# A change to a kernel

A Trainium2 kernel in Tile. Each change is traced through the code before it is run; then its result is given, and at the end why.

## The inputs

From the reference program:

~~~python
kernel_name = 'mk_macaron_d1_jaxref_r8_b4f904'
~~~

The reference program's inputs, by name, type and shape:

~~~text
L0_attn_u: float32 [8, 512, 128]
L0_attn_WA: float32 [128, 128]
L0_attn_WB: float32 [128, 128]
L0_attn_WAf: float32 [128, 128]
L0_attn_WBf: float32 [128, 128]
L0_attn_w1: float32 [1, 128]
L0_attn_w2: float32 [1, 128]
L0_attn_b: float32 [1]
L0_attn_Wc: float32 [1, 128]
L0_ffn_centroids: float32 [64, 128]
L0_ffn_expert_biases: float32 [64]
L0_ffn_Ws_up: float32 [128, 64]
L0_ffn_Ws_down: float32 [64, 128]
L0_ffn_W_up: float32 [64, 128, 64]
L0_ffn_W_down: float32 [64, 64, 128]
~~~

## The kernel

This version passes the check below.

~~~python
from contextlib import ExitStack
import concourse.bass as bass
import concourse.tile as tile
from concourse import mybir
from concourse.masks import make_identity
from concourse._compat import with_exitstack
F32 = mybir.dt.float32
AF = mybir.ActivationFunctionType
ALU = mybir.AluOpType
AX = mybir.AxisListType
P = 128
EPS_LN = 1e-5
EPS_W = 1e-8
LOWEST = -3.4028234663852886e38
GROUP = 4
SCALE_LAG = 16
DOWN_LAG = 19
CW_BUFS = 4
@with_exitstack
def macaron_kernel(
    ctx: ExitStack,
    tc: tile.TileContext,
    x: bass.AP,
    wb: bass.AP,
    wbf: bass.AP,
    w1: bass.AP,
    w2: bass.AP,
    b: bass.AP,
    centroids: bass.AP,
    expert_biases: bass.AP,
    ws_up: bass.AP,
    ws_down: bass.AP,
    w_up: bass.AP,
    w_down: bass.AP,
    out: bass.AP,
):
    nc = tc.nc
    B, T, D = x.shape
    E, _, F = w_up.shape
    NT = T // P
    NP = E // 2
    NG = NP // GROUP
    D1 = D + 1
    assert D == P and 2 * F == P and NP % GROUP == 0
    const = ctx.enter_context(tc.tile_pool(name="const", bufs=1))
    resid = ctx.enter_context(tc.tile_pool(name="resid", bufs=1))
    norm = ctx.enter_context(tc.tile_pool(name="norm", bufs=2))
    route = ctx.enter_context(tc.tile_pool(name="route", bufs=2))
    small = ctx.enter_context(tc.tile_pool(name="small", bufs=4))
    cwp = ctx.enter_context(tc.tile_pool(name="cwp", bufs=CW_BUFS))
    hid = ctx.enter_context(tc.tile_pool(name="hid", bufs=DOWN_LAG + 3))
    dram = ctx.enter_context(tc.tile_pool(name="dram", bufs=2, space=bass.MemoryType.DRAM))
    ps_up = ctx.enter_context(tc.tile_pool(name="ps_up", bufs=4, space=bass.MemoryType.PSUM))
    ps_y = ctx.enter_context(tc.tile_pool(name="ps_y", bufs=2, space=bass.MemoryType.PSUM))
    ps_m = ctx.enter_context(tc.tile_pool(name="ps_m", bufs=2, space=bass.MemoryType.PSUM))
    ctx.enter_context(tc.manual_schedule())
    xs = [
        resid.tile([P, NT, D], F32, tag=f"x{s}", name=f"x{s}") for s in range(B)
    ]
    ident = const.tile([P, P], F32, name="ident")
    make_identity(nc, ident)
    minus_half = const.tile([P, NT], F32, name="minus_half")
    nc.gpsimd.memset(minus_half, -0.5)
    first = const.tile([P, P], F32, name="first")
    last = const.tile([P, P], F32, name="last")
    nc.gpsimd.memset(first, 0.0)
    nc.gpsimd.memset(last, 0.0)
    nc.gpsimd.tensor_copy(first[:, 0:1], ident[:, 0:1])
    nc.gpsimd.tensor_copy(last[:, P - 1 : P], ident[:, P - 1 : P])
    warm = const.tile([P, 1], F32, name="warm")
    nc.scalar.activation(warm, ident[:, 0:1], AF.Silu)
    def load_x(s):
        nc.sync.dma_start(out=xs[s], in_=x[s].rearrange("(n p) d -> p n d", p=P))
    wup = const.tile([P, E, F], F32, name="wup")
    wdn = const.tile([P, NP, D], F32, name="wdn")
    wsup = const.tile([P, F], F32, name="wsup")
    wsdn = const.tile([F, D], F32, name="wsdn")
    cent = const.tile([E, D], F32, name="cent")
    bias_bc = const.tile([P, E], F32, name="bias_bc")
    wb_sb = const.tile([D, D], F32, name="wb_sb")
    wbf_sb = const.tile([D, D], F32, name="wbf_sb")
    w12 = const.tile([P, 2, D], F32, name="w12")
    w12c = const.tile([D, 2], F32, name="w12c")
    b_bc = const.tile([P, 1], F32, name="b_bc")
    def load_up(e0, e1):
        nc.sync.dma_start(
            out=wup[:, e0:e1, :], in_=w_up[e0:e1].rearrange("e d f -> d e f")
        )
    def load_down(e0, e1):
        nc.sync.dma_start(
            out=wdn[:, e0 // 2 : e1 // 2, :],
            in_=w_down[e0:e1].rearrange("(q two) f d -> (two f) q d", two=2),
        )
    load_x(0)
    nc.sync.dma_start(out=cent, in_=centroids)
    nc.sync.dma_start(out=wsup, in_=ws_up)
    load_up(0, E // 8)
    nc.sync.dma_start(out=bias_bc, in_=expert_biases.partition_broadcast(P))
    load_up(E // 8, E // 4)
    load_up(E // 4, E // 2)
    load_up(E // 2, E)
    nc.sync.dma_start(out=wsdn, in_=ws_down)
    load_down(0, E // 4)
    load_x(1)
    for e0 in range(E // 4, E, E // 4):
        load_down(e0, e0 + E // 4)
    for s in range(2, B):
        load_x(s)
    nc.sync.dma_start(out=wb_sb, in_=wb)
    nc.sync.dma_start(out=wbf_sb, in_=wbf)
    nc.sync.dma_start(out=w12[:, 0, :], in_=w1[0].partition_broadcast(P))
    nc.sync.dma_start(out=w12[:, 1, :], in_=w2[0].partition_broadcast(P))
    with nc.allow_non_contiguous_dma(reason="two columns, once"):
        nc.sync.dma_start(out=w12c[:, 0:1], in_=w1.rearrange("o d -> d o"))
        nc.sync.dma_start(out=w12c[:, 1:2], in_=w2.rearrange("o d -> d o"))
    nc.sync.dma_start(out=b_bc, in_=b.partition_broadcast(P))
    def transposed(dst, src, rows):
        ps = ps_m.tile([P, 512], F32, tag="m", name="turn_ps")
        nc.tensor.transpose(ps[:, :rows], src, ident[:rows, :rows])
        nc.scalar.copy(dst, ps[:, :rows])
    cent_t = const.tile([P, E], F32, name="cent_t")
    transposed(cent_t, cent, E)
    mix_b = const.tile([P, D1], F32, name="mix_b")
    mix_bf = const.tile([P, D1], F32, name="mix_bf")
    half_b = const.tile([P, 1], F32, name="half_b")
    def make_mix():
        for k, (dst, src) in enumerate(((mix_b, wb_sb), (mix_bf, wbf_sb))):
            transposed(dst[:, :D], src, D)
            ps = ps_m.tile([P, 512], F32, tag="m", name="gate_ps")
            nc.tensor.matmul(
                ps[:, 0:1], lhsT=src, rhs=w12c[:, k : k + 1], start=True, stop=True
            )
            nc.scalar.copy(dst[:, D:D1], ps[:, 0:1])
            yield
        nc.scalar.mul(half_b, b_bc, 0.5)
    def stats(src, name):
        st = small.tile([P, NT, nc.vector.BN_STATS_DIM], F32, tag="st", name=f"st_{name}")
        mv = small.tile([P, NT, nc.vector.BN_AGGR_DIM], F32, tag="mv", name=f"mv_{name}")
        for j in range(NT):
            nc.vector.bn_stats(st[:, j, :], src[:, j, :])
        for j in range(NT):
            nc.vector.bn_aggr(mv[:, j, :], st[:, j, :])
        rstd = small.tile([P, NT], F32, tag="rstd", name=f"rstd_{name}")
        nc.gpsimd.tensor_scalar(rstd, mv[:, :, 1], EPS_LN, None, ALU.add)
        nc.gpsimd.tensor_tensor(rstd, rstd, minus_half, ALU.pow)
        return mv, rstd
    def normed(src, mv, rstd, width, name):
        u = norm.tile([P, NT, width], F32, tag=f"u{width}", name=f"u_{name}")
        for j in range(NT):
            nc.vector.tensor_scalar(
                u[:, j, :D],
                src[:, j, :],
                mv[:, j, 0:1],
                rstd[:, j : j + 1],
                ALU.subtract,
                ALU.mult,
            )
        return u
    def turned(src, name):
        ps = ps_m.tile([P, 512], F32, tag="m", name=f"ps_{name}")
        for j in range(NT):
            nc.tensor.transpose(ps[:, j * P : (j + 1) * P], src[:, j, :D], ident)
        return ps
    def mix(s):
        xt = xs[s]
        mv, rstd = stats(xt, f"mix{s}")
        yield
        u = normed(xt, mv, rstd, D1, f"mix{s}")
        for k, j in ((0, 0), (1, NT - 1)):
            ew = norm.tile([P, D], F32, tag="ew", name=f"ew{s}_{k}")
            nc.vector.tensor_tensor(ew, u[:, j, :D], w12[:, k, :], ALU.mult)
            nc.vector.tensor_reduce(u[:, j, D:D1], ew, AX.X, ALU.add)
        yield
        yield
        ps = turned(u, f"mixt{s}")
        ut = norm.tile([P, T + 1], F32, tag="mixt", name=f"mixt{s}")
        nc.gpsimd.memset(ut[:, 0:1], 0.0)
        nc.gpsimd.memset(ut[:, T : T + 1], 0.0)
        nc.scalar.copy(ut[:, 1:T], ps[:, 1:T])
        yield
        yield
        gam = small.tile([P, NT], F32, tag="gam", name=f"gam{s}")
        halves = []
        for half in range(NT // 2):
            pfb = ps_m.tile([P, 2, D1], F32, tag="m", name=f"pfb{s}_{half}")
            halves.append(pfb)
            for k in range(2):
                j = 2 * half + k
                edge = j == 0
                if edge:
                    nc.tensor.matmul(
                        pfb[:, k, :], lhsT=first, rhs=u[:, j, :], start=True, stop=False
                    )
                nc.tensor.matmul(
                    pfb[:, k, :],
                    lhsT=ut[:, j * P : (j + 1) * P],
                    rhs=mix_b,
                    start=not edge,
                    stop=False,
                )
                edge = j == NT - 1
                nc.tensor.matmul(
                    pfb[:, k, :],
                    lhsT=ut[:, j * P + 1 : (j + 1) * P + 1],
                    rhs=mix_bf,
                    start=False,
                    stop=not edge,
                )
                if edge:
                    nc.tensor.matmul(
                        pfb[:, k, :], lhsT=last, rhs=u[:, j, :], start=False, stop=True
                    )
            nc.scalar.activation(
                gam[:, 2 * half : 2 * half + 2],
                pfb[:, :, D],
                AF.Tanh,
                bias=half_b,
                scale=0.5,
            )
            yield
        sg = small.tile([P, NT], F32, tag="sg", name=f"sg{s}")
        nc.vector.tensor_scalar(sg, gam, 0.5, 0.5, ALU.mult, ALU.add)
        rest = small.tile([P, NT], F32, tag="rest", name=f"rest{s}")
        nc.vector.tensor_scalar(rest, gam, -0.5, 0.5, ALU.mult, ALU.add)
        for j in range(NT):
            nc.vector.scalar_tensor_tensor(
                xt[:, j, :],
                halves[j // 2][:, j % 2, :D],
                sg[:, j : j + 1],
                xt[:, j, :],
                ALU.mult,
                ALU.add,
            )
        yield
        for j in range(NT):
            nc.vector.scalar_tensor_tensor(
                xt[:, j, :], u[:, j, :D], rest[:, j : j + 1], xt[:, j, :], ALU.mult, ALU.add
            )
        yield
    items = [(layer, s) for layer in range(2) for s in range(B)]
    uts = {}
    cw_ts = {}
    cw_tiles = {}
    def load_cw(g):
        i, q = divmod(g, NG)
        t = cwp.tile([P, GROUP, T], F32, tag="cw", name=f"cw{g}")
        rows = cw_ts[i][2 * GROUP * q : 2 * GROUP * (q + 1), :].rearrange(
            "(g two) t -> two g t", two=2
        )
        for e in range(2):
            nc.sync.dma_start(
                out=t[e * F : (e + 1) * F, :, :], in_=rows[e].partition_broadcast(F)
            )
        cw_tiles[g] = t
    def prep(i):
        layer, s = items[i]
        if layer == 1:
            yield from mix(s)
        mv, rstd = stats(xs[s], f"f{i}")
        yield
        u = normed(xs[s], mv, rstd, D, f"f{i}")
        yield
        yield
        ps = turned(u, f"ft{i}")
        ut = norm.tile([P, T], F32, tag="ut", name=f"ut{i}")
        nc.scalar.copy(ut, ps)
        uts[i] = ut
        yield
        pa = ps_m.tile([P, NT, E], F32, tag="m", name=f"pa{i}")
        for j in range(NT):
            nc.tensor.matmul(
                pa[:, j, :], lhsT=ut[:, j * P : (j + 1) * P], rhs=cent_t, start=True, stop=True
            )
        yield
        biased = route.tile([P, NT, E], F32, tag="biased", name=f"biased{i}")
        nc.vector.tensor_tensor(
            biased, pa, bias_bc.unsqueeze(1).to_broadcast([P, NT, E]), ALU.add
        )
        sig = route.tile([P, NT, E], F32, tag="rsig", name=f"rsig{i}")
        nc.scalar.activation(sig, pa, AF.Sigmoid)
        top = route.tile([P, NT, 8], F32, tag="top", name=f"top{i}")
        left = route.tile([P, NT, E], F32, tag="left", name=f"left{i}")
        for j in range(NT):
            nc.vector.max(top[:, j, :], biased[:, j, :])
        yield
        for j in range(NT):
            nc.vector.match_replace(left[:, j, :], top[:, j, :], biased[:, j, :], LOWEST)
        yield
        cw = route.tile([P, NT, E], F32, tag="cw", name=f"cwtok{i}")
        nc.vector.tensor_tensor(left, left, biased, ALU.not_equal)
        nc.vector.tensor_tensor(cw, sig, left, ALU.mult)
        yield
        tot = small.tile([P, NT], F32, tag="tot", name=f"tot{i}")
        nc.vector.tensor_reduce(tot, cw, AX.X, ALU.add)
        nc.vector.tensor_scalar(tot, tot, EPS_W, None, ALU.add)
        inv = small.tile([P, NT], F32, tag="inv", name=f"inv{i}")
        nc.vector.reciprocal(inv, tot)
        nc.vector.tensor_tensor(
            cw, cw, inv.unsqueeze(2).to_broadcast([P, NT, E]), ALU.mult
        )
        yield
        yield
        pc = ps_m.tile([P, 512], F32, tag="m", name=f"pc{i}")
        for j in range(NT):
            nc.tensor.transpose(pc[:E, j * P : (j + 1) * P], cw[:, j, :], ident)
        cw_sb = route.tile([E, T], F32, tag="cw_sb", name=f"cw_sb{i}")
        nc.scalar.copy(cw_sb, pc[:E, :])
        cw_t = dram.tile([E, T], F32, tag="cw_t", name=f"cw_t{i}")
        nc.sync.dma_start(out=cw_t, in_=cw_sb)
        cw_ts[i] = cw_t
    def finish(i, yt):
        layer, s = items[i]
        po = ps_m.tile([P, NT, D], F32, tag="m", name=f"po{i}")
        for j in range(NT):
            nc.tensor.transpose(po[:, j, :], yt[:, j * P : (j + 1) * P], ident)
        nc.vector.tensor_tensor(xs[s], po, xs[s], ALU.add)
        if layer == 1:
            nc.sync.dma_start(out=out[s].rearrange("(n p) d -> p n d", p=P), in_=xs[s])
    NB = NP + 1
    hs = {}
    ys = {}
    later = {}
    def up(n):
        i, blk = divmod(n, NB)
        rows = F if blk == 0 else P
        ph = ps_up.tile([P, T], F32, tag="ph", name=f"ph{n}")
        if blk == 0:
            w = wsup
        else:
            pair = blk - 1
            w = wup[:, 2 * pair : 2 * pair + 2, :].rearrange("d e f -> d (e f)")
        nc.tensor.matmul(ph[:rows, :], lhsT=w, rhs=uts[i], start=True, stop=True)
        h = hid.tile([P, T], F32, tag="h", name=f"h{n}")
        nc.scalar.activation(h[:rows, :], ph[:rows, :], AF.Silu)
        hs[n] = h
    def scale(n):
        i, blk = divmod(n, NB)
        if blk == 0:
            return
        q, g = divmod(blk - 1, GROUP)
        group = i * NG + q
        h = hs[n]
        nc.vector.tensor_tensor(h, h, cw_tiles[group][:, g, :], ALU.mult)
        if g == GROUP - 1:
            cw_tiles.pop(group)
            if group + CW_BUFS < len(items) * NG:
                load_cw(group + CW_BUFS)
    def down(n):
        i, blk = divmod(n, NB)
        if blk == 0:
            ys[i] = ps_y.tile([P, T], F32, tag="y", name=f"y{i}")
            w, h = wsdn, hs.pop(n)[:F, :]
        else:
            w, h = wdn[:, blk - 1, :], hs.pop(n)
        nc.tensor.matmul(ys[i], lhsT=w, rhs=h, start=blk == 0, stop=blk == NB - 1)
        if blk == NB - 1:
            yt = norm.tile([P, T], F32, tag="yt", name=f"yt{i}")
            nc.scalar.mul(yt, ys.pop(i), 0.5)
            later[n + 2] = lambda: finish(i, yt)
    total = len(items) * NB
    coming = prep(0)
    while 0 not in uts:
        next(coming)
    mixing = make_mix()
    for n in range(total + DOWN_LAG):
        i, blk = divmod(n, NB)
        if n < total:
            if blk == 0 and i > 0:
                for _ in coming or ():
                    pass
            if i > 0 and blk == 1 or i == 0 and blk == SCALE_LAG - 2:
                for _ in coming or ():
                    pass
                if i == 0:
                    for g in range(CW_BUFS):
                        load_cw(g)
                coming = prep(i + 1) if i + 1 < len(items) else None
            up(n)
        if 0 <= n - SCALE_LAG < total:
            scale(n - SCALE_LAG)
        if n >= DOWN_LAG:
            down(n - DOWN_LAG)
        if n - DOWN_LAG in later:
            later.pop(n - DOWN_LAG)()
        if coming is not None and n < total:
            next(coming, None)
        if i == 1 and n < total:
            next(mixing, None)
    for k in sorted(later):
        later[k]()
_INS = [
    "L0_attn_u",
    "L0_attn_WB",
    "L0_attn_WBf",
    "L0_attn_w1",
    "L0_attn_w2",
    "L0_attn_b",
    "L0_ffn_centroids",
    "L0_ffn_expert_biases",
    "L0_ffn_Ws_up",
    "L0_ffn_Ws_down",
    "L0_ffn_W_up",
    "L0_ffn_W_down",
]
_OUTS = [((8, 512, 128), "float32")]
def kernel(**inputs):
    import numpy as _np
    import concourse.bacc as _bacc
    import concourse.tile as _tile
    from concourse import mybir as _mybir
    from concourse.bass_utils import run_bass_kernel_spmd as _run
    nc = _bacc.Bacc("TRN2", target_bir_lowering=False, num_devices=1)
    arrays, args = {}, []
    for name in _INS:
        a = _np.ascontiguousarray(inputs[name])
        arrays[f"in_{name}_dram"] = a
        args.append(nc.dram_tensor(f"in_{name}_dram", a.shape, _mybir.dt.from_np(a.dtype), kind="ExternalInput").ap())
    for i, (shape, dtype) in enumerate(_OUTS):
        dt = _mybir.dt.from_np(_np.dtype(dtype))
        args.append(nc.dram_tensor(f"out_{i}_dram", shape, dt, kind="ExternalOutput").ap())
    with _tile.TileContext(nc) as tc:
        macaron_kernel(tc, *args)
    r = _run(nc, [arrays], core_ids=[0])
    return r.results[0]["out_0_dram"]
~~~

## The check

Each version is built for the chip and then run in the instruction-level simulator with its race detector on. The run must end, and the outputs must be finite and agree with the reference within bounds. A version can fail by a data race, a semaphore race, a deadlock, NaN or inf, wrong values, a read of memory that it has not written, or a refusal by the build. The simulator fills memory that was never written with NaN and refuses most reads of bytes that still belong to an earlier tile. Tile gives a tile its slot at its first write; tiles of one tag take their slots in the order in which the code first writes them, while other ready work may be reordered; a deadlock over slots is found when the kernel is built.

## Change 1, to the kernel above

~~~diff
--- before.py
+++ after.py
@@ -13,9 +13,11 @@
 EPS_W = 1e-8
 LOWEST = -3.4028234663852886e38
 GROUP = 4
-SCALE_LAG = 16
-DOWN_LAG = 19
+SCALE_LAG = 22
+DOWN_LAG = 25
 CW_BUFS = 4
+FIRST = 14
+SHARED = (8, 16)
 @with_exitstack
 def macaron_kernel(
     ctx: ExitStack,
@@ -40,8 +42,9 @@
     NT = T // P
     NP = E // 2
     NG = NP // GROUP
-    D1 = D + 1
-    assert D == P and 2 * F == P and NP % GROUP == 0
+    H = T // 2
+    NH = NT // 2
+    assert D == P and 2 * F == P and E == F and NT == 4 and NP % GROUP == 0
     const = ctx.enter_context(tc.tile_pool(name="const", bufs=1))
     resid = ctx.enter_context(tc.tile_pool(name="resid", bufs=1))
     norm = ctx.enter_context(tc.tile_pool(name="norm", bufs=2))
@@ -61,20 +64,14 @@
     make_identity(nc, ident)
     minus_half = const.tile([P, NT], F32, name="minus_half")
     nc.gpsimd.memset(minus_half, -0.5)
-    first = const.tile([P, P], F32, name="first")
-    last = const.tile([P, P], F32, name="last")
-    nc.gpsimd.memset(first, 0.0)
-    nc.gpsimd.memset(last, 0.0)
-    nc.gpsimd.tensor_copy(first[:, 0:1], ident[:, 0:1])
-    nc.gpsimd.tensor_copy(last[:, P - 1 : P], ident[:, P - 1 : P])
     warm = const.tile([P, 1], F32, name="warm")
     nc.scalar.activation(warm, ident[:, 0:1], AF.Silu)
     def load_x(s):
         nc.sync.dma_start(out=xs[s], in_=x[s].rearrange("(n p) d -> p n d", p=P))
     wup = const.tile([P, E, F], F32, name="wup")
     wdn = const.tile([P, NP, D], F32, name="wdn")
-    wsup = const.tile([P, F], F32, name="wsup")
-    wsdn = const.tile([F, D], F32, name="wsdn")
+    wsl = const.tile([P, 2, 2, F], F32, name="wsl")
+    wsdn = const.tile([P, D], F32, name="wsdn")
     cent = const.tile([E, D], F32, name="cent")
     bias_bc = const.tile([P, E], F32, name="bias_bc")
     wb_sb = const.tile([D, D], F32, name="wb_sb")
@@ -93,46 +90,54 @@
         )
     load_x(0)
     nc.sync.dma_start(out=cent, in_=centroids)
-    nc.sync.dma_start(out=wsup, in_=ws_up)
+    for k in range(2):
+        nc.sync.dma_start(out=wsl[:, k, k, :], in_=ws_up)
     load_up(0, E // 8)
     nc.sync.dma_start(out=bias_bc, in_=expert_biases.partition_broadcast(P))
     load_up(E // 8, E // 4)
     load_up(E // 4, E // 2)
     load_up(E // 2, E)
-    nc.sync.dma_start(out=wsdn, in_=ws_down)
+    load_x(1)
     load_down(0, E // 4)
-    load_x(1)
-    for e0 in range(E // 4, E, E // 4):
-        load_down(e0, e0 + E // 4)
-    for s in range(2, B):
-        load_x(s)
-    nc.sync.dma_start(out=wb_sb, in_=wb)
-    nc.sync.dma_start(out=wbf_sb, in_=wbf)
-    nc.sync.dma_start(out=w12[:, 0, :], in_=w1[0].partition_broadcast(P))
-    nc.sync.dma_start(out=w12[:, 1, :], in_=w2[0].partition_broadcast(P))
-    with nc.allow_non_contiguous_dma(reason="two columns, once"):
-        nc.sync.dma_start(out=w12c[:, 0:1], in_=w1.rearrange("o d -> d o"))
-        nc.sync.dma_start(out=w12c[:, 1:2], in_=w2.rearrange("o d -> d o"))
-    nc.sync.dma_start(out=b_bc, in_=b.partition_broadcast(P))
+    load_down(E // 4, E // 2)
+    def load_rest():
+        for k in range(2):
+            nc.sync.dma_start(out=wsdn[k * F : (k + 1) * F, :], in_=ws_down)
+        load_down(E // 2, E)
+        for s in range(2, B):
+            load_x(s)
+        nc.sync.dma_start(out=wb_sb, in_=wb)
+        nc.sync.dma_start(out=wbf_sb, in_=wbf)
+        nc.sync.dma_start(out=w12[:, 0, :], in_=w1[0].partition_broadcast(P))
+        nc.sync.dma_start(out=w12[:, 1, :], in_=w2[0].partition_broadcast(P))
+        with nc.allow_non_contiguous_dma(reason="two columns, once"):
+            nc.sync.dma_start(out=w12c[:, 0:1], in_=w1.rearrange("o d -> d o"))
+            nc.sync.dma_start(out=w12c[:, 1:2], in_=w2.rearrange("o d -> d o"))
+        nc.sync.dma_start(out=b_bc, in_=b.partition_broadcast(P))
     def transposed(dst, src, rows):
         ps = ps_m.tile([P, 512], F32, tag="m", name="turn_ps")
         nc.tensor.transpose(ps[:, :rows], src, ident[:rows, :rows])
         nc.scalar.copy(dst, ps[:, :rows])
-    cent_t = const.tile([P, E], F32, name="cent_t")
-    transposed(cent_t, cent, E)
-    mix_b = const.tile([P, D1], F32, name="mix_b")
-    mix_bf = const.tile([P, D1], F32, name="mix_bf")
+    turn_ps = ps_m.tile([P, 512], F32, tag="m", name="cent_ps")
+    nc.tensor.transpose(turn_ps[:, :E], cent, ident[:E, :E])
+    for k in range(2):
+        nc.scalar.copy(wsl[:, k, 1 - k, :], turn_ps[:, :E])
+    mix_b = const.tile([P, D], F32, name="mix_b")
+    mix_bf = const.tile([P, D], F32, name="mix_bf")
+    gate = const.tile([P, 2, D], F32, name="gate")
     half_b = const.tile([P, 1], F32, name="half_b")
     def make_mix():
+        nc.scalar.mul(half_b, b_bc, 0.5)
         for k, (dst, src) in enumerate(((mix_b, wb_sb), (mix_bf, wbf_sb))):
-            transposed(dst[:, :D], src, D)
-            ps = ps_m.tile([P, 512], F32, tag="m", name="gate_ps")
-            nc.tensor.matmul(
-                ps[:, 0:1], lhsT=src, rhs=w12c[:, k : k + 1], start=True, stop=True
-            )
-            nc.scalar.copy(dst[:, D:D1], ps[:, 0:1])
+            transposed(dst, src, D)
+            w_rep = norm.tile([D, P], F32, tag="w_rep", name=f"w_rep{k}")
+            nc.vector.tensor_copy(w_rep, w12c[:, k : k + 1].to_broadcast([D, P]))
             yield
-        nc.scalar.mul(half_b, b_bc, 0.5)
+            yield
+            ps = ps_m.tile([P, 512], F32, tag="m", name=f"gate_ps{k}")
+            nc.tensor.matmul(ps[:, :D], lhsT=w_rep, rhs=src, start=True, stop=True)
+            nc.scalar.copy(gate[:, k, :], ps[:, :D])
+            yield
     def stats(src, name):
         st = small.tile([P, NT, nc.vector.BN_STATS_DIM], F32, tag="st", name=f"st_{name}")
         mv = small.tile([P, NT, nc.vector.BN_AGGR_DIM], F32, tag="mv", name=f"mv_{name}")
@@ -144,11 +149,11 @@
         nc.gpsimd.tensor_scalar(rstd, mv[:, :, 1], EPS_LN, None, ALU.add)
         nc.gpsimd.tensor_tensor(rstd, rstd, minus_half, ALU.pow)
         return mv, rstd
-    def normed(src, mv, rstd, width, name):
-        u = norm.tile([P, NT, width], F32, tag=f"u{width}", name=f"u_{name}")
+    def normed(src, mv, rstd, name):
+        u = norm.tile([P, NT, D], F32, tag="u", name=f"u_{name}")
         for j in range(NT):
             nc.vector.tensor_scalar(
-                u[:, j, :D],
+                u[:, j, :],
                 src[:, j, :],
                 mv[:, j, 0:1],
                 rstd[:, j : j + 1],
@@ -159,86 +164,85 @@
     def turned(src, name):
         ps = ps_m.tile([P, 512], F32, tag="m", name=f"ps_{name}")
         for j in range(NT):
-            nc.tensor.transpose(ps[:, j * P : (j + 1) * P], src[:, j, :D], ident)
+            nc.tensor.transpose(ps[:, j * P : (j + 1) * P], src[:, j, :], ident)
         return ps
+    def dot(acc, u, w, name):
+        junk = norm.tile([P, D], F32, tag="junk", name=f"junk_{name}")
+        nc.vector.tensor_tensor_reduce(
+            out=junk,
+            in0=u,
+            in1=w,
+            scale=1.0,
+            scalar=0.0,
+            op0=ALU.mult,
+            op1=ALU.add,
+            accum_out=acc,
+        )
     def mix(s):
         xt = xs[s]
         mv, rstd = stats(xt, f"mix{s}")
         yield
-        u = normed(xt, mv, rstd, D1, f"mix{s}")
-        for k, j in ((0, 0), (1, NT - 1)):
-            ew = norm.tile([P, D], F32, tag="ew", name=f"ew{s}_{k}")
-            nc.vector.tensor_tensor(ew, u[:, j, :D], w12[:, k, :], ALU.mult)
-            nc.vector.tensor_reduce(u[:, j, D:D1], ew, AX.X, ALU.add)
-        yield
+        u = normed(xt, mv, rstd, f"mix{s}")
+        yield
+        own = small.tile([P, NT], F32, tag="own", name=f"own{s}")
+        nxt = small.tile([P, NT + 1], F32, tag="nxt", name=f"nxt{s}")
+        for j in range(NT):
+            dot(nxt[:, j : j + 1], u[:, j, :], gate[:, 1, :], f"n{s}_{j}")
+        dot(nxt[:, NT : NT + 1], u[:, NT - 1, :], w12[:, 1, :], f"nl{s}")
+        succ = dram.tile([P + 1, NT], F32, tag="succ", name=f"succ{s}")
+        with nc.allow_non_contiguous_dma(reason="a word for each token"):
+            nc.sync.dma_start(out=succ[:P, :], in_=nxt[:, :NT])
+            nc.sync.dma_start(out=succ[P : P + 1, : NT - 1], in_=nxt[0:1, 1:NT])
+            nc.sync.dma_start(out=succ[P : P + 1, NT - 1 : NT], in_=nxt[P - 1 : P, NT : NT + 1])
         yield
         ps = turned(u, f"mixt{s}")
+        for j in range(NT):
+            dot(own[:, j : j + 1], u[:, j, :], gate[:, 0, :], f"o{s}_{j}")
+        first = small.tile([P, 1], F32, tag="first", name=f"first{s}")
+        dot(first, u[:, 0, :], w12[:, 0, :], f"of{s}")
+        nc.vector.tensor_copy(own[0:1, 0:1], first[0:1, :])
         ut = norm.tile([P, T + 1], F32, tag="mixt", name=f"mixt{s}")
         nc.gpsimd.memset(ut[:, 0:1], 0.0)
         nc.gpsimd.memset(ut[:, T : T + 1], 0.0)
         nc.scalar.copy(ut[:, 1:T], ps[:, 1:T])
+        ends = small.tile([P, 2], F32, tag="ends", name=f"ends{s}")
+        nc.scalar.copy(ends, ps[:, 0 : T : T - 1])
+        yield
+        got = small.tile([P, NT], F32, tag="got", name=f"got{s}")
+        nc.sync.dma_start(out=got, in_=succ[1 : P + 1, :])
+        yield
+        pf = ps_m.tile([P, T], F32, tag="m", name=f"pf{s}")
+        nc.tensor.matmul(pf, lhsT=mix_b, rhs=ut[:, 0:T], start=True, stop=False)
+        nc.tensor.matmul(pf, lhsT=mix_bf, rhs=ut[:, 1 : T + 1], start=False, stop=True)
+        f = norm.tile([P, T], F32, tag="f", name=f"f{s}")
+        nc.scalar.copy(f, pf)
+        nc.vector.tensor_tensor(f[:, 0 : T : T - 1], f[:, 0 : T : T - 1], ends, ALU.add)
         yield
         yield
         gam = small.tile([P, NT], F32, tag="gam", name=f"gam{s}")
-        halves = []
-        for half in range(NT // 2):
-            pfb = ps_m.tile([P, 2, D1], F32, tag="m", name=f"pfb{s}_{half}")
-            halves.append(pfb)
-            for k in range(2):
-                j = 2 * half + k
-                edge = j == 0
-                if edge:
-                    nc.tensor.matmul(
-                        pfb[:, k, :], lhsT=first, rhs=u[:, j, :], start=True, stop=False
-                    )
-                nc.tensor.matmul(
-                    pfb[:, k, :],
-                    lhsT=ut[:, j * P : (j + 1) * P],
-                    rhs=mix_b,
-                    start=not edge,
-                    stop=False,
-                )
-                edge = j == NT - 1
-                nc.tensor.matmul(
-                    pfb[:, k, :],
-                    lhsT=ut[:, j * P + 1 : (j + 1) * P + 1],
-                    rhs=mix_bf,
-                    start=False,
-                    stop=not edge,
-                )
-                if edge:
-                    nc.tensor.matmul(
-                        pfb[:, k, :], lhsT=last, rhs=u[:, j, :], start=False, stop=True
-                    )
-            nc.scalar.activation(
-                gam[:, 2 * half : 2 * half + 2],
-                pfb[:, :, D],
-                AF.Tanh,
-                bias=half_b,
-                scale=0.5,
-            )
-            yield
+        nc.vector.tensor_tensor(gam, own, got, ALU.add)
+        nc.scalar.activation(gam, gam, AF.Tanh, bias=half_b, scale=0.5)
+        pb = ps_m.tile([P, NT, D], F32, tag="m", name=f"pb{s}")
+        for j in range(NT):
+            nc.tensor.transpose(pb[:, j, :], f[:, j * P : (j + 1) * P], ident)
+        yield
         sg = small.tile([P, NT], F32, tag="sg", name=f"sg{s}")
         nc.vector.tensor_scalar(sg, gam, 0.5, 0.5, ALU.mult, ALU.add)
         rest = small.tile([P, NT], F32, tag="rest", name=f"rest{s}")
         nc.vector.tensor_scalar(rest, gam, -0.5, 0.5, ALU.mult, ALU.add)
         for j in range(NT):
             nc.vector.scalar_tensor_tensor(
-                xt[:, j, :],
-                halves[j // 2][:, j % 2, :D],
-                sg[:, j : j + 1],
-                xt[:, j, :],
-                ALU.mult,
-                ALU.add,
+                xt[:, j, :], pb[:, j, :], sg[:, j : j + 1], xt[:, j, :], ALU.mult, ALU.add
             )
         yield
         for j in range(NT):
             nc.vector.scalar_tensor_tensor(
-                xt[:, j, :], u[:, j, :D], rest[:, j : j + 1], xt[:, j, :], ALU.mult, ALU.add
+                xt[:, j, :], u[:, j, :], rest[:, j : j + 1], xt[:, j, :], ALU.mult, ALU.add
             )
         yield
     items = [(layer, s) for layer in range(2) for s in range(B)]
     uts = {}
+    shared = {}
     cw_ts = {}
     cw_tiles = {}
     def load_cw(g):
@@ -258,7 +262,7 @@
             yield from mix(s)
         mv, rstd = stats(xs[s], f"f{i}")
         yield
-        u = normed(xs[s], mv, rstd, D, f"f{i}")
+        u = normed(xs[s], mv, rstd, f"f{i}")
         yield
         yield
         ps = turned(u, f"ft{i}")
@@ -266,10 +270,28 @@
         nc.scalar.copy(ut, ps)
         uts[i] = ut
         yield
+        sl = ps_m.tile([P, 2, H], F32, tag="m", name=f"sl{i}")
+        hsh = small.tile([P, H], F32, tag="hsh", name=f"hsh{i}")
+        lg = route.tile([P, H], F32, tag="lg", name=f"lg{i}")
+        for k in range(2):
+            nc.tensor.matmul(
+                sl[:, k, :],
+                lhsT=wsl[:, k, :, :].rearrange("d a f -> d (a f)"),
+                rhs=ut[:, k * H : (k + 1) * H],
+                start=True,
+                stop=True,
+            )
+            at, other = slice(k * F, (k + 1) * F), slice((1 - k) * F, (2 - k) * F)
+            nc.vector.tensor_copy(lg[other, :], sl[other, k, :])
+            nc.scalar.activation(hsh[at, :], sl[at, k, :], AF.Silu)
+        shared[i] = hsh
+        yield
         pa = ps_m.tile([P, NT, E], F32, tag="m", name=f"pa{i}")
-        for j in range(NT):
-            nc.tensor.matmul(
-                pa[:, j, :], lhsT=ut[:, j * P : (j + 1) * P], rhs=cent_t, start=True, stop=True
+        for j in range(NH):
+            nc.tensor.transpose(
+                pa[:, 2 * j : 2 * j + 2, :].rearrange("p c e -> p (c e)"),
+                lg[:, j * P : (j + 1) * P],
+                ident,
             )
         yield
         biased = route.tile([P, NT, E], F32, tag="biased", name=f"biased{i}")
@@ -300,13 +322,18 @@
         )
         yield
         yield
-        pc = ps_m.tile([P, 512], F32, tag="m", name=f"pc{i}")
-        for j in range(NT):
-            nc.tensor.transpose(pc[:E, j * P : (j + 1) * P], cw[:, j, :], ident)
-        cw_sb = route.tile([E, T], F32, tag="cw_sb", name=f"cw_sb{i}")
-        nc.scalar.copy(cw_sb, pc[:E, :])
+        pc = ps_m.tile([P, H], F32, tag="m", name=f"pc{i}")
+        for j in range(NH):
+            nc.tensor.transpose(
+                pc[:, j * P : (j + 1) * P],
+                cw[:, 2 * j : 2 * j + 2, :].rearrange("p c e -> p (c e)"),
+                ident,
+            )
+        cw_sb = route.tile([P, H], F32, tag="cw_sb", name=f"cw_sb{i}")
+        nc.scalar.copy(cw_sb, pc)
         cw_t = dram.tile([E, T], F32, tag="cw_t", name=f"cw_t{i}")
-        nc.sync.dma_start(out=cw_t, in_=cw_sb)
+        nc.sync.dma_start(out=cw_t[:, H:], in_=cw_sb[:E, :])
+        nc.sync.dma_start(out=cw_t[:, :H], in_=cw_sb[E:, :])
         cw_ts[i] = cw_t
     def finish(i, yt):
         layer, s = items[i]
@@ -316,29 +343,19 @@
         nc.vector.tensor_tensor(xs[s], po, xs[s], ALU.add)
         if layer == 1:
             nc.sync.dma_start(out=out[s].rearrange("(n p) d -> p n d", p=P), in_=xs[s])
-    NB = NP + 1
     hs = {}
     ys = {}
     later = {}
     def up(n):
-        i, blk = divmod(n, NB)
-        rows = F if blk == 0 else P
+        i, pair = divmod(n, NP)
         ph = ps_up.tile([P, T], F32, tag="ph", name=f"ph{n}")
-        if blk == 0:
-            w = wsup
-        else:
-            pair = blk - 1
-            w = wup[:, 2 * pair : 2 * pair + 2, :].rearrange("d e f -> d (e f)")
-        nc.tensor.matmul(ph[:rows, :], lhsT=w, rhs=uts[i], start=True, stop=True)
+        w = wup[:, 2 * pair : 2 * pair + 2, :].rearrange("d e f -> d (e f)")
+        nc.tensor.matmul(ph, lhsT=w, rhs=uts[i], start=True, stop=True)
         h = hid.tile([P, T], F32, tag="h", name=f"h{n}")
-        nc.scalar.activation(h[:rows, :], ph[:rows, :], AF.Silu)
+        nc.scalar.activation(h, ph, AF.Silu)
         hs[n] = h
     def scale(n):
-        i, blk = divmod(n, NB)
-        if blk == 0:
-            return
-        q, g = divmod(blk - 1, GROUP)
-        group = i * NG + q
+        group, g = divmod(n, GROUP)
         h = hs[n]
         nc.vector.tensor_tensor(h, h, cw_tiles[group][:, g, :], ALU.mult)
         if g == GROUP - 1:
@@ -346,34 +363,51 @@
             if group + CW_BUFS < len(items) * NG:
                 load_cw(group + CW_BUFS)
     def down(n):
-        i, blk = divmod(n, NB)
-        if blk == 0:
+        i, pair = divmod(n, NP)
+        if pair == 0 and i not in ys:
             ys[i] = ps_y.tile([P, T], F32, tag="y", name=f"y{i}")
-            w, h = wsdn, hs.pop(n)[:F, :]
-        else:
-            w, h = wdn[:, blk - 1, :], hs.pop(n)
-        nc.tensor.matmul(ys[i], lhsT=w, rhs=h, start=blk == 0, stop=blk == NB - 1)
-        if blk == NB - 1:
+        nc.tensor.matmul(
+            ys[i],
+            lhsT=wdn[:, pair, :],
+            rhs=hs.pop(n),
+            start=pair == 0 and i % 2 == 0,
+            stop=pair == NP - 1,
+        )
+        if i % 2 == 0 and pair in SHARED:
+            if i + 1 not in ys:
+                ys[i + 1] = ps_y.tile([P, T], F32, tag="y", name=f"y{i + 1}")
+            k = SHARED.index(pair)
+            for at, item in sorted(((k, i), (1 - k, i + 1))):
+                rows = slice(at * F, (at + 1) * F)
+                nc.tensor.matmul(
+                    ys[item][:, at * H : (at + 1) * H],
+                    lhsT=wsdn[rows, :],
+                    rhs=shared[item][rows, :],
+                    start=item > i and k == 0,
+                    stop=False,
+                )
+        if pair == NP - 1:
             yt = norm.tile([P, T], F32, tag="yt", name=f"yt{i}")
             nc.scalar.mul(yt, ys.pop(i), 0.5)
             later[n + 2] = lambda: finish(i, yt)
-    total = len(items) * NB
+    total = len(items) * NP
     coming = prep(0)
-    while 0 not in uts:
+    while 0 not in shared:
         next(coming)
     mixing = make_mix()
     for n in range(total + DOWN_LAG):
-        i, blk = divmod(n, NB)
+        i, pair = divmod(n, NP)
         if n < total:
-            if blk == 0 and i > 0:
+            if pair == 0 and i > 0:
                 for _ in coming or ():
                     pass
-            if i > 0 and blk == 1 or i == 0 and blk == SCALE_LAG - 2:
+            if i > 0 and pair == 1 or i == 0 and pair == FIRST:
                 for _ in coming or ():
                     pass
                 if i == 0:
                     for g in range(CW_BUFS):
                         load_cw(g)
+                    load_rest()
                 coming = prep(i + 1) if i + 1 < len(items) else None
             up(n)
         if 0 <= n - SCALE_LAG < total:
@@ -384,7 +418,7 @@
             later.pop(n - DOWN_LAG)()
         if coming is not None and n < total:
             next(coming, None)
-        if i == 1 and n < total:
+        if i == 2 and n < total:
             next(mixing, None)
     for k in sorted(later):
         later[k]()
~~~

### Trace

1. The hunks, in order.
- Constants: `SCALE_LAG` 22, `DOWN_LAG` 25, `FIRST` 14, `SHARED` (8, 16). `hid` gets 28 slots.
- Const tiles: `first`, `last`, `wsup` and `cent_t` go. `wsl` [128,2,2,64], a doubled `wsdn` [128,128] and `gate` come.
- Loads: `load_rest()` defers half of `wdn`, `wsdn`, `xs[2..7]` and the mixing weights.
- `make_mix`: `w_rep` and `gate`; `half_b` moves first.
- `normed`/`turned`: one tag `u`, width 128.
- `dot` and `mix`: `nxt`, `own`, DRAM `succ`, `got`, `pf`, `f`, `ends`, `pb`.
- `prep`: `sl`, `hsh`, `lg`, packed transposes, `cw_t` in two halves.
- `up`/`scale`/`down`/main loop: 32 blocks per item, with shared-expert matmuls inserted into `down`.

2. Sizes. `assert ... E == F` with `2 * F == P` gives E = 64, NP = 32, NG = 8, T = 512, H = 256. `hid` grows by 6 × 2 KiB = 12 KiB to 56 KiB. The other pools are roughly: const 40, resid 16, norm 23, route 13, small 5, cwp 32 KiB. The sum is about 185 KiB, against about 208 KiB usable by the Trainium skill's SBUF page. PSUM is 4 + 2 + 2 = 8 banks, as before. Space closes.

3. Does the combined `wsl` matmul place rows correctly? For k = 0, columns 0–63 are `ws_up` (`wsl[:, k, k, :]`) and 64–127 the transposed centroids (`wsl[:, k, 1 - k, :]`). Hence `sl[0:64,0]` is shared-up for tokens 0–255 and `sl[64:128,0]` their logits. For k = 1 the halves swap for tokens 256–511. `hsh[at]` and `lg[other]` keep the same partitions, so nothing crosses lanes, and both loops together fill all 128 rows. All four `wsl` blocks are written before `prep(0)`.

4. The second `start=True` in bank `sl` clears bits, not data, and block k = 0 is already a complete product. ScalarE and VectorE read different quadrants of the bank, and Tile orders two engines on one bank. This closes.

5. Token order after packing: transposing `lg[:, j*P:(j+1)*P]` gives `pa[:, 2j]` = token tile 2 + j and `pa[:, 2j+1]` = tile j. Routing is per token, so the permutation is harmless inside. On return, `pc[0:64]` holds tiles 2 + j and goes to `cw_t[:, H:]`; `pc[64:128]` holds tiles j and goes to `cw_t[:, :H]`. The order is restored.

6. Accumulation in `ys`. Take i = 0. `down(0)` has start true over all 512 columns. At pair 8, k = 0, sorted order is (0, item 0), (1, item 1): `ys[0][:, 0:256]` accumulates, and `ys[1][:, 256:512]` starts, clearing the whole bank's bits. At pair 16, k = 1: (0, item 1) writes `ys[1][:, 0:256]` with start false on clear bits, so it overwrites; (1, item 0) adds into `ys[0][:, 256:512]`. Item 1's pair 0 has `start=pair == 0 and i % 2 == 0` false, and now every column's bit is set, so it adds. Each half receives exactly one shared term, with `rows` matching `hsh` rows. The Trainium skill's PSUM page states both rules: whole-bank bit clearing, and overwrite where the bit is clear.

7. Could two row tiles collide in one bank? Consecutive K = 64 matmuls at partitions 0 and 64 target `ys[0]` and `ys[1]`, which are different banks. The neighbours use all 128 rows and so share row groups with each. Between pair 8 and pair 16 many full-row matmuls intervene. This closes.

8. Is `shared[i + 1]` ready? `down(32i+8)` runs at n = 32i + 33, item i + 1 pair 1. `prep(i+1)` was drained at pair 0, n = 32i + 32. For i = 14, n = 481, item 15: ready. `hsh` has 4 slots; `shared[i]` is last read at n = 32i + 41, long before item i + 4. `y1` takes its slot at `down(8)`; `y2` at `down(64)` needs `y0`, whose `nc.scalar.mul(yt, ys.pop(i), 0.5)` was issued at `down(31)`. `y3` at `down(72)` needs `y1`, finished at `down(63)`. No cycle.

9. Weight timing. At n = 14 `prep(0)` drains, then `load_cw(0..3)`, then `load_rest()`. The first `scale` is n = 22. `wsdn` is first read at n = 33, `wdn` pair 16 at n = 41, `xs[2]` in `prep(2)` from n = 33; all are issued after the loads. `prep(1)` begins at n = 14 and reads `xs[1]`, loaded early. `make_mix` runs in item 2, after `load_rest`. Group 8 is loaded when group 4 ends, at n = 19 + 22 = 41, after `cw_ts[1]` exists, at n = 25. `cw_t` of item 0 is last loaded at n = 37; item 2's copy is written later, around n = 44. Live `h` tiles reach 26 of 28.

10. Could two `ps_m` slots deadlock? Only `pa` and `pb` are held across a yield. In item 2, `prep(3)` starts at pair 1 and takes `pa` at pair 6, reading it at pair 7; the last mixing allocation (`gate_ps1`) is at pair 5. `finish` comes at n = 32i + 31 + 2 + 25, item i + 1 pair 26. A layer-1 prep has about 10 + 12 steps, ending near pair 22. So no third allocation falls between a held tile and its reader. At n = 14 the drain is sequential. This closes.

11. The mix algebra. The old `mix_b[:, D]` was sum over k of `src[k,d] w[k]`; `gate` is `lhsT=w_rep, rhs=src`, the same vector on every partition. `own` is u_t·gate0, with token 0 replaced by u_0·w1 through `own[0:1, 0:1]`. `got[p,j]` is `succ[p+1,j]` = `nxt[p+1,j]`; row 128 holds `nxt[0,1:4]` and, in column 3, `nxt[127,4]`, which is u_511·w2. That equals the old gate, and bias and scale 0.5 are kept.

12. `pf` is the transposed form of the old product. `ut[:,0]` and `ut[:,512]` are zero; the identity terms return through `ends`, slice `0 : T : T - 1` = columns 0 and 511. These go to `f[:, 0]` and `f[:, 511]`, as `first` and `last` did. Reading that slice as two elements is ordinary Python counting; `ends` has shape 2, so another count would be refused by shape.

13. Are all bytes of `succ` written? Rows 0–127 are full, and row 128 gets columns 0–2 and 3. The read of rows 1–128 is in the same tile, so Tile orders it. `tensor_tensor_reduce` is all-SBUF from partition 0; its `accum_out` column is written before each reader. The Trainium skill does not say anything on that instruction's arguments; a refusal there stays a small risk. DMA touches only SBUF and DRAM, and GpSimd only memsets SBUF.

14. Stale names: `D1`, `NB`, `wsup`, `cent_t` and the old `first`/`last` have no remaining reader. `mix` and `prep` share tag `u` with 2 slots; the mix `u` is last read before the next but one is written.

15. Weighing. No fault has been met. The riskiest new access is the write of `ys[i+1]` in halves with a single start; it closes by `start=item > i and k == 0` with whole-bank bit clearing. The remaining doubt is the builder's acceptance of the strided slice and of `tensor_tensor_reduce`. The forecast is that the version passes.

Verdict before the run: it passes the check (chance of passing: 82 in 100).

### Result

The version passed the check.

## Why change 1 passed

A near version failed with a data race:

~~~text
PsumBankConflict: PSUM bank conflict (core 0): PE WRITE(y0_404) and the earlier PE WRITE(y0_404) both use PSUM bank 4, partitions 0-31, and nothing orders them: the earlier instruction is PE instruction #51 and engine PE is only synchronized with PE instructions through #43. PSUM collision: two Tensor Engine matmuls from different row tiles (stationary operands at SBUF partitions 0 and 64, tiling mode 64x128) write the same PSUM bank quadrant (partitions 0-127 and 0-127) without ordering. The PE array runs different row tiles of one tiling mode concurrently; on trn2 this is NRT error 1004 (PSUM_COLLISION) at 4 or more fp32 columns per matmul and silently wrong sums at 1-2 columns.
[cut]
~~~

From that version to this one:

~~~diff
--- before.py
+++ after.py
@@ -18,4 +18,5 @@
 CW_BUFS = 4
 FIRST = 14
+SHARED = (8, 16)
 @with_exitstack
 def macaron_kernel(
@@ -271,5 +272,5 @@
         yield
         sl = ps_m.tile([P, 2, H], F32, tag="m", name=f"sl{i}")
-        hsh = route.tile([P, H], F32, tag="hsh", name=f"hsh{i}")
+        hsh = small.tile([P, H], F32, tag="hsh", name=f"hsh{i}")
         lg = route.tile([P, H], F32, tag="lg", name=f"lg{i}")
         for k in range(2):
@@ -364,5 +365,5 @@
     def down(n):
         i, pair = divmod(n, NP)
-        if pair == 0:
+        if pair == 0 and i not in ys:
             ys[i] = ps_y.tile([P, T], F32, tag="y", name=f"y{i}")
         nc.tensor.matmul(
@@ -370,17 +371,20 @@
             lhsT=wdn[:, pair, :],
             rhs=hs.pop(n),
-            start=pair == 0,
+            start=pair == 0 and i % 2 == 0,
             stop=pair == NP - 1,
         )
-        if pair in (1, 2):
-            k = pair - 1
-            at = slice(k * F, (k + 1) * F)
-            nc.tensor.matmul(
-                ys[i][:, k * H : (k + 1) * H],
-                lhsT=wsdn[at, :],
-                rhs=shared[i][at, :],
-                start=False,
-                stop=False,
-            )
+        if i % 2 == 0 and pair in SHARED:
+            if i + 1 not in ys:
+                ys[i + 1] = ps_y.tile([P, T], F32, tag="y", name=f"y{i + 1}")
+            k = SHARED.index(pair)
+            for at, item in sorted(((k, i), (1 - k, i + 1))):
+                rows = slice(at * F, (at + 1) * F)
+                nc.tensor.matmul(
+                    ys[item][:, at * H : (at + 1) * H],
+                    lhsT=wsdn[rows, :],
+                    rhs=shared[item][rows, :],
+                    start=item > i and k == 0,
+                    stop=False,
+                )
         if pair == NP - 1:
             yt = norm.tile([P, T], F32, tag="yt", name=f"yt{i}")
~~~

The likeliest break was a PSUM collision between the K=64 shared-expert matmuls. The rule is in the message and in the Trainium skill's PSUM page: different row tiles may not write one bank at the same time, and software must order them.

The near version wrote both halves of `ys[i]` at `pair in (1, 2)`, from SBUF partitions 0 and 64, one trip apart. A full-row `up` and `down` matmul stood between them. Yet the checker reported `y0_404` unordered, with PE synchronized only through #43.

In the passing version, `sorted(((k, i), (1 - k, i + 1)))` sends adjacent row tiles to two live tiles, hence two banks. Within one `ys` tile the row tiles change only between pairs 8 and 16, by `SHARED = (8, 16)`; the next tile in that slot waits for the `nc.scalar.mul` that reads the earlier one. For item 0 those are trips 33 and 41.

What orders them is likely the `ps_up` rotation. `up(38)` reuses the slot of `up(34)`, so it waits for the Silu that waited for `up(34)`, a matmul issued after pair 8's writes. Eight trips exceed the four slots; one trip does not. No run isolates this.

Accumulation holds too: `start=item > i and k == 0` clears that bank's bits once, and odd items begin pair 0 without a start.

On a chip. No chip run of this version is shown, and a pass in the simulator leaves that open.

The trace in hindsight. The forecast was right. Step 6 decided the sums; step 7 raised the real risk and gave the bank alternation, but closed the rest too cheaply. "Between pair 8 and pair 16 many full-row matmuls intervene" is true but by itself orders nothing for the race detector: the near version also had full-row matmuls between its two writes and failed. The waits on `ps_up` slots were not traced. Step 15 then ranks the single start above that collision.

Step 13 is false in "GpSimd only memsets SBUF": `nc.gpsimd.tensor_scalar` and `nc.gpsimd.tensor_tensor` in `stats` still run there, on SBUF, so nothing follows. Step 4's "different quadrants" holds only within one `k`: over both rounds ScalarE and VectorE each read all four quadrants of `sl`, so only the order that Tile gives two engines on one bank closes it. Step 9's drain at n = 14 finds nothing left, since `prep(0)` takes its last step at trip 6; this is harmless. The other slot and pair counts recount correctly. The pass settles the builder's acceptance of `tensor_tensor_reduce` and of the strided slices.

To carry over. When a change adds matmuls with K=64 operands at partitions 0 and 64, list for each PSUM bank the successive row tiles and find a wait that makes PE finish the first before the second. Full-row matmuls in between did not count as that wait here.
